# A change to a kernel

A Trainium2 kernel in Tile for eight cores. Each change is traced through the code before it is run; then its result is given, and at the end why.

## The reference

~~~python
import numpy as np
import jax
import jax.numpy as jnp
def _softmax(x, axis=-1):
    return jax.nn.softmax(x, axis=axis)
def _gelu(x):
    return jax.nn.gelu(x, approximate=True)
def _silu(x):
    return jax.nn.silu(x)
def _sigmoid(x):
    return jax.nn.sigmoid(x)
def _layernorm(x, axis=-1, eps=1e-05):
    m = jnp.mean(x, axis=axis, keepdims=True)
    v = jnp.var(x, axis=axis, keepdims=True)
    return (x - m) / jnp.sqrt(v + eps)
def _scatter_add(tgt, idx, src, axis=0):
    return tgt.at[idx].add(src)
def _segment_sum(src, seg, n):
    return jax.ops.segment_sum(src, seg, n)
kernel_name = 'mk_xattn_ffn_d1_seqx_r8_118266'
def setup_float32(seed: int=0):
    np.random.seed(seed)
    _w = jnp.asarray
    def _rec_inputs():
        import jax
        import jax.numpy as jnp
        _rk = jax.random.key(0)
        x = 7.22e-05 + 1 * jax.random.normal(jax.random.fold_in(_rk, 1), (4, 512, 128), jnp.float32)
        _lenS = 512 - jax.random.randint(jax.random.fold_in(_rk, 7), (4,), 0, max(1, 512 // 4) + 1, jnp.int32)
        _lenS2 = 77 - jax.random.randint(jax.random.fold_in(_rk, 8), (4,), 0, max(1, 77 // 4) + 1, jnp.int32)
        _ctx_1024P = jax.random.normal(jax.random.fold_in(_rk, 11), (4, 16, 128), jnp.float32)
        _ctx_1024c = jax.random.dirichlet(jax.random.fold_in(_rk, 511), 0.3 * jnp.ones((16,), jnp.float32), (4, 77))
        _ctx_1024t = jnp.einsum('bsk,bkd->bsd', _ctx_1024c, _ctx_1024P)
        _ctx_1024t = _ctx_1024t * jax.lax.rsqrt(jnp.mean(jnp.square(_ctx_1024t)) + 1e-12) * 0.953939
        ctx_1024 = 4.13588e-05 + 0.999923 * (_ctx_1024t + 0.3 * jax.random.normal(jax.random.fold_in(_rk, 611), (4, 77, 128), jnp.float32))
        return (x, ctx_1024)
    x, ctx_1024 = _rec_inputs()
    def _L0_xattn_setup():
        import jax, jax.numpy as jnp
        import numpy as np
        B, NQ, NK = (4, 256, 256)
        QDIM = CDIM = 128
        H, DH = (16, 64)
        SCALE = DH ** (-0.5)
        WSTD = 0.02
        key = jax.random.key(0)
        ks = jax.random.split(key, 6)
        inner = H * DH
        return {'x': jax.random.normal(ks[0], (B, NQ, QDIM), dtype=jnp.float32), 'context': jax.random.normal(ks[1], (B, NK, CDIM), dtype=jnp.float32), 'Wq': jax.random.normal(ks[2], (inner, QDIM), dtype=jnp.float32) * WSTD, 'Wk': jax.random.normal(ks[3], (inner, CDIM), dtype=jnp.float32) * WSTD, 'Wv': jax.random.normal(ks[4], (inner, CDIM), dtype=jnp.float32) * WSTD, 'Wo': jax.random.normal(ks[5], (QDIM, inner), dtype=jnp.float32) * WSTD, 'bo': jnp.zeros((QDIM,), dtype=jnp.float32)}
    _L0_xattn_all = _L0_xattn_setup()
    _L0_xattn_in = {k: v for k, v in _L0_xattn_all.items() if k in ('Wq', 'Wk', 'Wv', 'Wo', 'bo')}
    del _L0_xattn_all
    def _L0_ffn_setup():
        import jax, jax.numpy as jnp
        import numpy as np
        N_EMBD = 128
        NUM_EXPERTS = 8
        TOP_K = 2
        D_FF = 4 * N_EMBD
        B, S = (4, 256)
        key = jax.random.key(0)
        ks = jax.random.split(key, 7)
        scale = lambda fan_in: 1.0 / np.sqrt(fan_in)
        x = jax.random.normal(ks[0], (B, S, N_EMBD), dtype=jnp.float32)
        W_router = jax.random.normal(ks[1], (N_EMBD, NUM_EXPERTS), dtype=jnp.float32) * scale(N_EMBD)
        b_router = jnp.zeros((NUM_EXPERTS,), dtype=jnp.float32)
        W1 = jax.random.normal(ks[2], (NUM_EXPERTS, N_EMBD, D_FF), dtype=jnp.float32) * scale(N_EMBD)
        b1 = jnp.zeros((NUM_EXPERTS, D_FF), dtype=jnp.float32)
        W2 = jax.random.normal(ks[3], (NUM_EXPERTS, D_FF, N_EMBD), dtype=jnp.float32) * scale(D_FF)
        b2 = jnpp = jnp.zeros((NUM_EXPERTS, N_EMBD), dtype=jnp.float32)
        return {'x': x, 'W_router': W_router, 'b_router': b_router, 'W1': W1, 'b1': b1, 'W2': W2, 'b2': b2}
    _L0_ffn_all = _L0_ffn_setup()
    _L0_ffn_in = {k: v for k, v in _L0_ffn_all.items() if k in ('W_router', 'b_router', 'W1', 'b1', 'W2', 'b2')}
    del _L0_ffn_all
    return {'x': x, 'ctx_1024': ctx_1024, 'L0_xattn_Wq': _L0_xattn_in['Wq'], 'L0_xattn_Wk': _L0_xattn_in['Wk'], 'L0_xattn_Wv': _L0_xattn_in['Wv'], 'L0_xattn_Wo': _L0_xattn_in['Wo'], 'L0_xattn_bo': _L0_xattn_in['bo'], 'L0_ffn_W_router': _L0_ffn_in['W_router'], 'L0_ffn_b_router': _L0_ffn_in['b_router'], 'L0_ffn_W1': _L0_ffn_in['W1'], 'L0_ffn_b1': _L0_ffn_in['b1'], 'L0_ffn_W2': _L0_ffn_in['W2'], 'L0_ffn_b2': _L0_ffn_in['b2']}
def reference_float32(x, ctx_1024, L0_xattn_Wq, L0_xattn_Wk, L0_xattn_Wv, L0_xattn_Wo, L0_xattn_bo, L0_ffn_W_router, L0_ffn_b_router, L0_ffn_W1, L0_ffn_b1, L0_ffn_W2, L0_ffn_b2):
    import jax
    import jax.numpy as jnp
    def _L0_xattn_ref(x, context, Wq, Wk, Wv, Wo, bo):
        import jax, jax.numpy as jnp
        import numpy as np
        B, NQ, NK = (4, 256, 256)
        QDIM = CDIM = 128
        H, DH = (16, 64)
        SCALE = DH ** (-0.5)
        WSTD = 0.02
        b, nq, _ = x.shape
        nk = context.shape[1]
        q = (x @ Wq.T).reshape(b, nq, H, DH)
        k = (context @ Wk.T).reshape(b, nk, H, DH)
        v = (context @ Wv.T).reshape(b, nk, H, DH)
        sim = jnp.einsum('bihd,bjhd->bhij', q, k) * SCALE
        attn = jax.nn.softmax(sim, axis=-1)
        out = jnp.einsum('bhij,bjhd->bihd', attn, v).reshape(b, nq, H * DH)
        return out @ Wo.T + bo
    def _L0_ffn_ref(x, W_router, b_router, W1, b1, W2, b2):
        import jax, jax.numpy as jnp
        import numpy as np
        N_EMBD = 128
        NUM_EXPERTS = 8
        TOP_K = 2
        D_FF = 4 * N_EMBD
        B, S = (4, 256)
        Bv, Sv, D = x.shape
        flat_x = x.reshape(-1, D)
        T = flat_x.shape[0]
        logits = flat_x @ W_router + b_router
        top_vals, top_idx = jax.lax.top_k(logits, TOP_K)
        neg_inf = jnp.full_like(logits, -jnp.inf)
        sparse_logits = neg_inf.at[jnp.arange(T)[:, None], top_idx].set(top_vals)
        router_weights = jax.nn.softmax(sparse_logits, axis=-1)
        final_output = jnp.zeros_like(flat_x)
        for e in range(NUM_EXPERTS):
            expert_mask = jnp.any(top_idx == e, axis=-1)
            h = jax.nn.relu(flat_x @ W1[e] + b1[e])
            y = h @ W2[e] + b2[e]
            w = router_weights[:, e] * expert_mask.astype(x.dtype)
            final_output = final_output + y * w[:, None]
        return final_output.reshape(Bv, Sv, D)
    x = x + _L0_xattn_ref(_layernorm(x, axis=-1), ctx_1024, L0_xattn_Wq, L0_xattn_Wk, L0_xattn_Wv, L0_xattn_Wo, L0_xattn_bo)
    x = x + _L0_ffn_ref(_layernorm(x, axis=-1), L0_ffn_W_router, L0_ffn_b_router, L0_ffn_W1, L0_ffn_b1, L0_ffn_W2, L0_ffn_b2)
    return x
_drawn_inputs = setup_float32
def setup_float32(seed=0):
    import zlib
    import numpy as np
    out = dict(_drawn_inputs(seed))
    spreads = {'L0_xattn_bo': (0.0, 0.1),
     'L0_ffn_b_router': (0.0, 0.1),
     'L0_ffn_b1': (0.0, 0.1),
     'L0_ffn_b2': (0.0, 0.1)}
    factors = {'L0_xattn_Wq': 4.093, 'L0_xattn_Wk': 4.397}
    for name, (base, spread) in spreads.items():
        noise = np.random.default_rng([zlib.crc32(name.encode()), seed]).standard_normal(out[name].shape)
        drawn = base * np.exp(spread * noise) if base else spread * noise
        out[name] = jnp.asarray(drawn.astype(out[name].dtype))
    for name, factor in factors.items():
        out[name] = (out[name] * factor).astype(out[name].dtype)
    return out
def setup_inputs():
    return {k: jnp.asarray(v).astype(jnp.bfloat16) for k, v in setup_float32(0).items()}
def reference(**inputs):
    out = reference_float32(**{k: v.astype(jnp.float32) for k, v in inputs.items()})
    return jax.tree.map(lambda v: v.astype(jnp.bfloat16), out)
~~~

## The kernel

This version passes the check below.

~~~python
import concourse.tile as tile
import concourse.bass as bass
from concourse import mybir
from concourse.libnrt import PhysicalAddress, get_dma_mask_from_physical, logical_to_physical_core_id
from concourse.masks import make_identity
BF = mybir.dt.bfloat16
F32 = mybir.dt.float32
U32 = mybir.dt.uint32
I32 = mybir.dt.int32
ALU = mybir.AluOpType
ACTF = mybir.ActivationFunctionType
H, DH, NK, E, FC = 16, 64, 77, 8, 4
KA = 128 - NK
KB = NK - KA
NCH = 10
ROWS = H * NK
PAIRS = [(q2 * 4 + g, q2, g, g // 2, 2 * q2 + g % 2) for q2 in range(2) for g in range(4)]
SCALE = DH ** -0.5
NORM2 = 780.0
SAFE = 0x3E000000
ORDER = """
ch0 sq1:P xt0 sq2:A xt1 xT0:D sc02 sc00 vt1:D vm1 xT1:A xe02 vt0:D hi0 xr0:D sc01 sq0:P xe00 wf0:P xe01 sc12
vm2 vm0 ve0:A ve1:D ve2:D wm0 ps0 su00 su01 wm2 wx0:A wx2:A wf1:D wm1 re01 wf3:D pv01 oc01 pv00 re00 rn0 sp01
sp00 wf2:P wx1:D om01 oc00 om00 sc11 pn0 ok0 sc10 ps1 pj01 pj00 wf4:D wf7:P xe12 re11 wf5:D xe11 xe10 su10 vr0
fl0 ln0 su11 rn1 xb0:A rx0 sd0 pv11 oc11 pv10 re10 T0 sp11 es0 lg0 mx0 ix0 oh0 sp10 ye0:A om11 f0_3_0 f0_1_0
f0_2_0 pj11 oc10 wf6:P ex0 de0:D r0_3_0:A r0_1_0:A f0_4_0 r0_2_0:A om10 pj10 vr1 f0_0_0 ln1 g0_3 u0 w00 wb0:P
tu0 mc0:D f0_6_0 g0_2 r0_4_0:D wT0:D g0_1 wg0:P y0_3:D xb1:A rx1 lg1 mi0 sd1 r0_0_0:A y0_2:D mx1 ix1 T1 ex1
de1:P y0_1:D g0_4 oh1 ye1:A y0_4:D f0_5_0 g0_0 w01 f1_0_0 f1_2_0 u1 ba0:A a0_0:D r0_5_0:A r0_6_0:A f1_3_0 wb1:P
tu1 mc1:A f1_1_0 r1_0_0:D wT1:A r1_2_0:D r1_1_0:A f0_7_0 mi1 ba1:D wg1:P r1_3_0:A g1_0 f1_5_0 a0_1:P g1_1
a1_0:D a1_1:D f1_4_0 g1_2 r0_7_0:A g1_3 r1_4_0:A a1_2:D f1_6_0 g0_5 g1_4 a0_2:P r1_5_0:A a0_3:P a1_3:D f1_7_0
r1_6_0:A a0_4:P g1_5 r1_7_0:A g0_6 a0_5:D g1_6 g0_7 a1_4:D a1_5:D a0_6:D a1_6:D s0_7_0 g1_7 s1_7_1
"""
def input_shard_spec():
    return {
        "x": (("core_a", "core_b"), "hbm", None),
        "ctx_1024": (("core_a", "core_b"), None, None),
    }
def to_first(arm, rank):
    base = arm.logical - arm.logical % 8
    src, dst = (logical_to_physical_core_id(base + r, arm.node_id_4) for r in (rank, 0))
    return PhysicalAddress.from_phys(dst, node_id=arm.node_id_4), get_dma_mask_from_physical(src, dst)
def kernel(tc, ins, outs):
    nc = tc.nc
    out = outs[0]
    PE, ACT, DVE, POOL = mybir.EngineType.PE, mybir.EngineType.Activation, mybir.EngineType.DVE, mybir.EngineType.Pool
    with (
        tc.sbuf_pool(name="sb", bufs=1) as sb,
        tc.sbuf_pool(name="wk", bufs=2) as wk,
        tc.sbuf_pool(name="ff", bufs=8) as ff,
        tc.psum_pool(name="ps", bufs=6) as pp,
        tc.psum_pool(name="pa", bufs=2) as ppa,
        tc.manual_schedule(engines={PE, ACT, DVE, POOL}),
    ):
        def ps32():
            return pp.tile([128, 512], F32, name="ps")
        def ps16():
            return pp.tile([128, 1024], BF, name="ps")
        ones = sb.tile([128, 128], BF, name="ones")
        nc.vector.memset(ones[:], 1.0)
        wsrc = sb.tile([128, 512], BF, name="wsrc")
        nc.vector.memset(wsrc[:], 0.0)
        wps = ppa.tile([128, 512], F32, name="pa")
        def warm(n, cols=512):
            for _ in range(n):
                nc.tensor.matmul(wps[:, :cols], lhsT=ones[:], rhs=wsrc[:, :cols], start=True, stop=True)
        x_sb = sb.tile([128, 2, 128], BF, name="x_sb")
        wk_sb = sb.tile([128, 4, 2, 128], BF, name="wk_sb")
        wq_sb = sb.tile([128, 4, 2, 128], BF, name="wq_sb")
        wv_sb = sb.tile([128, 4, 2, 128], BF, name="wv_sb")
        wo_sb = sb.tile([128, 1024], BF, name="wo_sb")
        ctx_sb = sb.tile([NK, 128], BF, name="ctx_sb")
        boT = sb.tile([128, 1], BF, name="boT")
        brb = sb.tile([128, 8], BF, name="brb")
        b2P = sb.tile([128, 128], BF, name="b2P")
        w1_sb = sb.tile([128, E, 512], BF, name="w1_sb")
        w1_raw = sb.tile([128, E, 512], BF, name="w1_raw")
        w1_last = sb.tile([128, E, 512], BF, name="w1_last")
        w2_sb = sb.tile([128, E, 4, 128], BF, name="w2_sb")
        ident = sb.tile([128, 128], BF, name="ident")
        make_identity(nc, ident[:])
        cwr = sb.tile([128, 145], BF, name="cwr")
        wr_sb = sb.tile([128, 8], BF, name="wr_sb")
        def wview(k):
            return ins[k][:, :].rearrange("(g p k) c -> p g k c", g=4, p=128)
        nc.vector.memset(b2P[:], 0.0)
        nc.sync.dma_start(out=wk_sb[:, 0:2], in_=wview("L0_xattn_Wk")[:, 0:2])
        nc.scalar.dma_start(out=ctx_sb[:], in_=ins["ctx_1024"][0, :, :])
        nc.scalar.preload_act_table_set("natural_log_exp_and_others")
        nc.sync.dma_start(out=wk_sb[:, 2:4], in_=wview("L0_xattn_Wk")[:, 2:4])
        nc.sync.dma_start(out=x_sb[:], in_=ins["x"][0, :, :].rearrange("(p t) d -> p t d", p=128))
        nc.sync.dma_start(out=wq_sb[:], in_=wview("L0_xattn_Wq"))
        nc.sync.dma_start(out=wv_sb[:], in_=wview("L0_xattn_Wv"))
        nc.sync.dma_start(out=wo_sb[:], in_=ins["L0_xattn_Wo"][:, :])
        nc.sync.dma_start(out=wr_sb[:], in_=ins["L0_ffn_W_router"][:, :])
        nc.sync.dma_start(out=boT[:], in_=ins["L0_xattn_bo"][:].unsqueeze(1))
        for e0, e1 in ((0, 2), (2, 4), (4, 6), (6, 8)):
            w1v = ins["L0_ffn_W1"][e0:e1, :, :].rearrange("e d f -> d e f")
            nc.sync.dma_start(out=w1_raw[0:127, e0:e1, :], in_=w1v[0:127])
            nc.sync.dma_start(out=w1_last[0:127, e0:e1, :], in_=w1v[127:128].broadcast_to([127, e1 - e0, 512]))
        nc.sync.dma_start(out=w1_sb[127:128, :, :], in_=ins["L0_ffn_b1"][:, :].unsqueeze(0))
        nc.sync.dma_start(out=brb[:], in_=ins["L0_ffn_b_router"][:].unsqueeze(0).broadcast_to([128, 8]))
        nc.sync.dma_start(out=b2P[0:8, :], in_=ins["L0_ffn_b2"][:, :])
        for e0, e1 in ((0, 4), (4, 8)):
            nc.sync.dma_start(out=w2_sb[:, e0:e1, :, :], in_=ins["L0_ffn_W2"][e0:e1, :, :].rearrange("e (p c) d -> p e c d", p=128))
        eps = sb.tile([128, 1], F32, name="eps")
        zc = sb.tile([128, 128 + NK + 128], BF, name="zc")
        zr = sb.tile([128, 2, 2, 2, 32], BF, name="zr")
        kp = sb.tile([128, NCH * 128], BF, name="kp")
        sq = sb.tile([128, NCH * 128], BF, name="sq")
        wgb = [sb.tile([128, 128], BF, name=f"wgb{t}") for t in range(2)]
        v_main = sb.tile([128, 8, 128], BF, name="v_main")
        v_rest = sb.tile([128, 8, 128], BF, name="v_rest")
        selL = sb.tile([128, NCH, 16], BF, name="selL")
        nc.vector.memset(eps[:], 1e-5)
        nc.vector.memset(zc[:], 0.0)
        nc.vector.memset(zr[:], 0.0)
        nc.vector.memset(selL[:], 0.0)
        nc.vector.memset(kp[:, 1024:], 0.0)
        nc.vector.memset(v_rest[:, :, 0:64], 0.0)
        ynT = sb.tile([128, 2, 128], BF, name="ynT")
        head = sb.tile([128, 2], BF, name="head")
        nc.gpsimd.memset(head[:], 1.0)
        nc.gpsimd.affine_select(out=head[:, 0:1], in_=head[:, 0:1], compare_op=ALU.is_ge, fill=0.0, base=NK - 1, pattern=[[0, 1]], channel_multiplier=-1)
        nc.gpsimd.affine_select(out=head[:, 1:2], in_=head[:, 1:2], compare_op=ALU.is_ge, fill=0.0, base=-NK, pattern=[[0, 1]], channel_multiplier=1)
        sflat = selL[:].rearrange("p c m -> p (c m)")
        for par in range(2):
            nc.gpsimd.tensor_copy(out=sflat[:, par * 8 : par * 8 + 7 * 17 + 1 : 17], in_=head[:, par : par + 1].broadcast_to([128, 8]))
        for P, q2, g, r, i in PAIRS:
            nc.gpsimd.memset(selL[32 * i : 32 * i + KB, 8 + r, 8 + P : 9 + P], 1.0)
        for t in range(2):
            nc.gpsimd.memset(wgb[t][:], 0.0)
        every = sb.tile([128, 7, 256], BF, name="every")
        iota8 = sb.tile([128, E], F32, name="iota8")
        for e in range(E):
            nc.gpsimd.memset(iota8[:, e : e + 1], float(e))
        boB = sb.tile([128, 128], BF, name="boB")
        nc.gpsimd.tensor_scalar(out=cwr[:, 0:128], in0=ident[:], scalar1=-1.0 / 128, scalar2=None, op0=ALU.add)
        nc.gpsimd.memset(cwr[:, 136:137], 1.0 / 128)
        nc.gpsimd.memset(every[:], 0.0)
        def evac(eng, out, in_):
            if eng is ACT:
                nc.scalar.copy(out=out, in_=in_)
            else:
                nc.vector.tensor_copy(out=out, in_=in_)
        def stats_a(src):
            st = wk.tile([128, 6], F32, name="st")
            nc.vector.bn_stats(out=st[:], in_=src)
            return st
        warm(4)
        xnT = sb.tile([128, 2, 128], BF, name="xnT")
        xrT = sb.tile([128, 2, 128], BF, name="xrT")
        xn = sb.tile([128, 2, 128], BF, name="xn")
        wkT = sb.tile([128, 1024], BF, name="wkT")
        wvT = sb.tile([128, 4, 8, 32], BF, name="wvT")
        kT = sb.tile([128, 4, 2, NK], BF, name="kT")
        pk = [ps16(), ps16()]
        pc = ppa.tile([128, 1024], BF, name="pa")
        pvt = ps16()
        pxt = pc[:, 128:640]
        pkt = [ps32(), ps32()]
        def wk_t(i):
            nc.tensor.transpose(out=pk[i // 4][:, i % 4 * 128 : (i % 4 + 1) * 128], in_=wk_sb[:, i // 2, i % 2, :], identity=ident[:])
        def wv_t(i):
            nc.tensor.transpose(out=pvt[:, i * 128 : (i + 1) * 128], in_=wv_sb[:, i // 2, i % 2, :], identity=ident[:])
        def kt_mm(hf):
            for i in range(4):
                nc.tensor.matmul(pkt[hf][:, i * NK : (i + 1) * NK], lhsT=wkT[:, (hf * 4 + i) * 128 : (hf * 4 + i + 1) * 128], rhs=zc[:, 128 : 128 + NK], start=True, stop=True)
        def kt_evac(hf, eng):
            evac(eng, kT[:, hf * 2 : hf * 2 + 2].rearrange("p g k j -> p (g k j)"), pkt[hf][:, : 4 * NK])
        for i in range(4):
            wk_t(i)
        nc.tensor.transpose(out=pc[:, :NK], in_=ctx_sb[:], identity=ident[:NK, :NK])
        for i in range(4, 8):
            wk_t(i)
        evac(DVE, wkT[:, :512], pk[0][:, :512])
        nc.vector.tensor_copy(out=zc[:, 128 : 128 + NK], in_=pc[:, :NK])
        mv1 = sb.tile([128, 2, 2], F32, name="mv1")
        rs1 = sb.tile([128, 2], F32, name="rs1")
        lnv1 = sb.tile([128, 2], F32, name="lnv1")
        xc = sb.tile([128, 2, 128], F32, name="xc")
        st = stats_a(x_sb[:, 0, :])
        evac(DVE, wkT[:, 512:], pk[1][:, :512])
        nc.vector.bn_aggr(out=mv1[:, 0, :], in_=st[:])
        st = stats_a(x_sb[:, 1, :])
        nc.vector.bn_aggr(out=mv1[:, 1, :], in_=st[:])
        nc.gpsimd.tensor_tensor(out=xc[:], in0=x_sb[:], in1=mv1[:, :, 0:1].broadcast_to([128, 2, 128]), op=ALU.subtract)
        kt_mm(0)
        warm(1, 256)
        kt_mm(1)
        for t in range(2):
            nc.tensor.transpose(out=pxt[:, t * 128 : (t + 1) * 128], in_=x_sb[:, t, :], identity=ident[:])
        kt_evac(0, ACT)
        kt_evac(1, ACT)
        nc.scalar.activation(out=lnv1[:], in_=mv1[:, :, 1], func=ACTF.Ln, bias=eps[:])
        nc.scalar.activation(out=rs1[:], in_=lnv1[:], func=ACTF.Exp, scale=-0.5)
        for t in range(2):
            nc.gpsimd.tensor_tensor(out=xn[:, t, :], in0=xc[:, t, :], in1=rs1[:, t : t + 1].broadcast_to([128, 128]), op=ALU.mult)
        warm(1, 256)
        woX = sb.tile([128, 8, 137], BF, name="woX")
        bank = [ps32() for _ in range(4)]
        for g in range(4):
            for k in range(2):
                for q in range(4):
                    p = slice(32 * q, 32 * q + 32)
                    nc.tensor.matmul(bank[q][:, g * NK : (g + 1) * NK], lhsT=wq_sb[p, g, k, :], rhs=kT[p, g, k, :], start=(k == 0), stop=(k == 1), tile_position=(32 * q, 0))
        for i in range(8):
            wv_t(i)
        kmain = kp[:, 0:1024].rearrange("c (q g n) -> c q g n", q=2, g=4)
        krest = kp[:, 1024:].rearrange("c (r q s n) -> c q r s n", r=2, q=2, s=2)
        for q2, eng in ((0, DVE), (1, ACT)):
            ev = bank[2 * q2][:, : 4 * NK].rearrange("c (g j) -> c g j", g=4)
            od = bank[2 * q2 + 1][:, : 4 * NK].rearrange("c (g j) -> c g j", g=4)
            evac(eng, kmain[:, q2, :, NK:128], od[:, :, 0:KA])
            evac(eng, krest[:, q2, :, :, 0:KB], od[:, :, KA:].rearrange("c (r s) j -> c r s j", r=2))
            evac(eng, kmain[:, q2, :, 0:NK], ev)
        for s in range(2):
            nc.gpsimd.tensor_copy(out=zr[:, s, :, s, 0:KB], in_=zc[:, 128 + KA : 128 + NK].unsqueeze(1).broadcast_to([128, 2, KB]))
        nc.gpsimd.tensor_copy(out=boB[:], in_=boT[:].broadcast_to([128, 128]))
        et = sb.tile([128, 2, NCH, 128], BF, name="et")
        def w1_fold(eng, e):
            eng.tensor_tensor(out=w1_sb[0:127, e, :], in0=w1_raw[0:127, e, :], in1=w1_last[0:127, e, :], op=ALU.subtract)
        okb = sb.tile([128, NCH], F32, name="okb")
        okp = sb.tile([128, 1], BF, name="okp")
        esc = sb.tile([128, 1], F32, name="esc")
        wgt = sb.tile([128, 2, E], F32, name="wgt")
        oT = sb.tile([128, 2, 8, 128], BF, name="oT")
        wT = [sb.tile([128, 128], BF, name=f"wT{t}") for t in range(2)]
        res = sb.tile([128, 2, 128], BF, name="res")
        acc = sb.tile([128, 2, 128], F32, name="acc")
        pas, O, R, oc, pt, hT, rt = {}, {}, {}, {}, {}, {}, {}
        ONCE = "sq pn ok fl es xt xT sc xe vt vm ve xr ch hi wm wx wf".split()
        def run_once(k, t, q2, where):
            veng = nc.gpsimd if where == "P" else nc.vector
            eng = DVE if where == "D" else ACT
            if k == "sq":
                c = slice(512 * t, min(512 * t + 512, NCH * 128))
                if where == "A":
                    nc.scalar.activation(out=sq[:, c], in_=kp[:, c], func=ACTF.Square)
                else:
                    veng.tensor_tensor(out=sq[:, c], in0=kp[:, c], in1=kp[:, c], op=ALU.mult)
            elif k == "pn":
                pn = pt["pn"] = ps32()
                for c in range(NCH):
                    nc.tensor.matmul(pn[:, c : c + 1], lhsT=sq[:, c * 128 : (c + 1) * 128], rhs=ones[:, 0:1], start=True, stop=True)
            elif k == "xt":
                p = pt["xt", t] = pxt[:, 256:384] if t == 0 else ps16()[:, 0:128]
                nc.tensor.transpose(out=p, in_=xn[:, t, :], identity=ident[:])
            elif k == "xT":
                evac(eng, xnT[:, t, :], pt["xt", t])
            elif k == "ok":
                nc.vector.tensor_scalar(out=okb[:], in0=pt["pn"][:, :NCH], scalar1=NORM2, scalar2=1.0, op0=ALU.is_le, op1=ALU.min, accum_out=okp[:])
            elif k == "fl":
                nc.tensor.matmul(pt["pn"][:, 16:17], lhsT=ones[:], rhs=okp[:], start=True, stop=True)
            elif k == "es":
                nc.vector.tensor_scalar(out=esc[:], in0=pt["pn"][:, 16:17], scalar1=127.5, scalar2=SCALE, op0=ALU.is_ge, op1=ALU.mult)
            elif k == "sc":
                ps = pt["sc", t, q2] = ps32()
                for i, c in enumerate(range(8, 10) if q2 == 2 else range(4 * q2, 4 * q2 + 4)):
                    nc.tensor.matmul(ps[:, i * 128 : (i + 1) * 128], lhsT=kp[:, c * 128 : (c + 1) * 128], rhs=xnT[:, t, :], start=True, stop=True)
            elif k == "xe":
                n = 2 if q2 == 2 else 4
                nc.scalar.activation(out=et[:, t, 4 * q2 : 4 * q2 + n, :].rearrange("j m i -> j (m i)"), in_=pt["sc", t, q2][:, : n * 128], func=ACTF.Exp, scale=SCALE)
            elif k == "vt":
                evac(eng, wvT[:].rearrange("c (v w) i r -> c i v w r", w=2)[:, :, :, t, :], pvt[:].rearrange("c (i v w r) -> c i v w r", i=8, v=2, w=2)[:, :, :, t, :])
            elif k == "vm":
                heads = wvT[:].rearrange("c (q w) i r -> c q w (i r)", w=2)
                ps = pt["vm", t] = ps32()
                if t < 2:
                    nc.tensor.matmul(ps[:], lhsT=zc[:, 128:256] if t == 0 else zc[:, KA : KA + 128], rhs=heads[:, :, t, :], start=True, stop=True)
                else:
                    for s in range(2):
                        nc.tensor.matmul(ps[:, s * 256 : (s + 1) * 256], lhsT=zr[:, s].rearrange("c q t n -> c (q t n)"), rhs=heads[:, :, 1, :].rearrange("c q (h s n) -> c q h s n", h=2, s=2)[:, :, :, s, :], start=True, stop=True)
            elif k == "ve":
                ps = pt["vm", t]
                if t < 2:
                    evac(eng, v_main[:, :, 64 * t : 64 * t + 64].rearrange("p s (r k) -> p s k r", k=2), ps[:].rearrange("p (s k r) -> p s k r", s=8, k=2))
                else:
                    for s in range(2):
                        evac(eng, v_rest[:, s::2, 64:128].rearrange("p s (r k) -> p s k r", k=2), ps[:, s * 256 : (s + 1) * 256].rearrange("p (s k r) -> p s k r", s=4, k=2))
            elif k == "xr":
                evac(eng, xrT[:].rearrange("p t i -> p (t i)"), pxt[:, 0:256])
            elif k == "ch":
                nc.tensor.matmul(wps[:, 0:8], lhsT=cwr[:, 0:128], rhs=wr_sb[:], start=True, stop=True)
            elif k == "hi":
                nc.vector.tensor_copy(out=cwr[:, 128:136], in_=wps[:, 0:8])
                nc.vector.tensor_tensor(out=cwr[:, 137:145], in0=wps[:, 0:8], in1=cwr[:, 128:136], op=ALU.subtract)
            elif k == "wm":
                p = pt["wm", t] = ps32()
                for i, a in enumerate(range(3 * t, min(3 * t + 3, 8))):
                    nc.tensor.matmul(p[:, i * 137 : (i + 1) * 137], lhsT=wo_sb[:, a * 128 : (a + 1) * 128], rhs=cwr[:, 0:137], start=True, stop=True)
            elif k == "wx":
                n = min(3, 8 - 3 * t)
                evac(eng, woX[:, 3 * t : 3 * t + n, :].rearrange("p a o -> p (a o)"), pt["wm", t][:, 0 : n * 137])
            else:
                w1_fold(veng, t)
        def run(name, first):
            name, _, where = name.partition(":")
            if "_" in name:
                cell_step(name[0], name[1:].split("_"), where)
                return
            k, t = name[:2], int(name[2 if name[:1] != "u" and name[:1] != "T" else 1])
            if name[0] in "uT":
                k = name[0]
            q2 = int(name[3]) if len(name) > 3 else 0
            veng = nc.gpsimd if where == "P" else nc.vector
            if k in ONCE:
                if first:
                    run_once(k, t, q2, where)
            elif k == "ps":
                pa = pas[t] = ppa.tile([128, 512], F32, name="pa")
                nc.tensor.matmul(pa[:, 0:137], lhsT=boB[:], rhs=cwr[:, 0:137], start=True, stop=False, skip_group_check=True)
                nc.tensor.matmul(pa[:, 0:137], lhsT=xrT[:, t, :], rhs=cwr[:, 0:137], start=False, stop=False, skip_group_check=True)
                for lhsT in (boB[:], xrT[:, t, :]):
                    nc.tensor.matmul(pa[:, 128:136], lhsT=lhsT, rhs=cwr[:, 137:145], start=False, stop=False, skip_group_check=True)
            elif k in ("pv", "re"):
                new = (t, q2) not in O
                if new:
                    O[t, q2] = ps32()
                w = slice(64 * q2, 64 * q2 + 64)
                for g in range(4):
                    o = O[t, q2][:, g * 128 : (g + 1) * 128]
                    if k == "pv":
                        nc.tensor.matmul(o, lhsT=v_main[:, 4 * q2 + g, :], rhs=et[:, t, 4 * q2 + g, :], start=(new and g == 0), stop=not new, skip_group_check=True)
                    else:
                        nc.tensor.matmul(o, lhsT=v_rest[w, 4 * q2 + g, :], rhs=et[w, t, 8 + g // 2, :], start=(new and g == 0), stop=not new, skip_group_check=True, tile_position=(64 * q2, 0))
            elif k == "su":
                for c in (8, 9, 0, 1, 2, 3) if q2 == 0 else (4, 5, 6, 7):
                    nc.tensor.matmul(pas[t][:, 144:160], lhsT=et[:, t, c, :], rhs=selL[:, c, :], start=False, stop=(c == 7), skip_group_check=True)
            elif k == "rn":
                rn = pt["rn", t] = wk.tile([128, 16], BF, name="rn")
                with nc.allow_low_precision("1 / sum to bf16, like the attention weights"):
                    nc.vector.reciprocal(out=rn[:], in_=pas[t][:, 144:160])
            elif k == "sp":
                rb = R[t, q2] = ps32()
                for g in range(4):
                    for par in range(2):
                        h = par * 8 + 4 * q2 + g
                        nc.tensor.matmul(rb[64 * par : 64 * par + 64, g * 128 : (g + 1) * 128], lhsT=pt["rn", t][:, h : h + 1].broadcast_to([128, 64]), rhs=ident[:], start=True, stop=True, tile_position=(0, 64 * par))
            elif k == "oc":
                oc[t, q2] = ff.tile([128, 512], F32, name="oc")
                nc.scalar.copy(out=oc[t, q2][:], in_=O.pop((t, q2))[:])
            elif k == "om":
                nc.vector.tensor_tensor(out=oT[:, t, 4 * q2 : 4 * q2 + 4, :].rearrange("p g i -> p (g i)"), in0=R[t, q2][:], in1=oc[t, q2][:], op=ALU.mult)
            elif k == "pj":
                for g in range(4):
                    nc.tensor.matmul(pas[t][:, 0:137], lhsT=oT[:, t, 4 * q2 + g, :], rhs=woX[:, 2 * g + q2, :], start=False, stop=False, skip_group_check=True)
            elif k == "xb":
                pt["xb", t] = wk.tile([128, 128], BF, name="xb")
                evac(DVE if where == "D" else ACT, pt["xb", t][:, 0:127], pas[t][:, 0:127])
            elif k == "vr":
                pt["vr", t] = wk.tile([128, 1], F32, name="vr")
                nc.scalar.activation(out=wk.tile([128, 128], BF, name="vrs")[:], in_=pas[t][:, 0:128], func=ACTF.Square, accum_out=pt["vr", t][:])
            elif k == "ln":
                pt["ln", t] = wk.tile([128, 1], F32, name="lnv")
                nc.scalar.activation(out=pt["ln", t][:], in_=pt["vr", t][:], func=ACTF.Ln, scale=1.0 / 128, bias=eps[:])
            elif k == "sd":
                nc.scalar.activation(out=pt["xb", t][:, 127:128], in_=pt["ln", t][:], func=ACTF.Exp, scale=0.5)
            elif k == "rx":
                pt["rs", t] = wk.tile([128, 1], F32, name="rs")
                nc.scalar.activation(out=pt["rs", t][:], in_=pt["ln", t][:], func=ACTF.Exp, scale=-0.5)
            elif k == "mc":
                pt["mc", t] = wk.tile([128, 1], F32, name="mc")
                evac(DVE if where == "D" else ACT, pt["mc", t][:], pas[t][:, 136:137])
            elif k == "T":
                pt["T", t] = ps16()
                nc.tensor.transpose(out=pt["T", t][:, 0:128], in_=pt["xb", t][:], identity=ident[:])
            elif k == "ye":
                evac(DVE if where == "D" else ACT, ynT[:, t, :], pt["T", t][:, 0:128])
            elif k == "lg":
                rt["lg", t] = wk.tile([128, E], F32, name="lg")
                nc.vector.scalar_tensor_tensor(out=rt["lg", t][:], in0=pas[t][:, 128:136], scalar=pt["rs", t][:], in1=brb[:], op0=ALU.mult, op1=ALU.add)
            elif k == "mx":
                rt["m8", t] = wk.tile([128, 8], F32, name="m8")
                nc.vector.max(out=rt["m8", t][:], in_=rt["lg", t][:])
            elif k == "ix":
                rt["ix", t] = wk.tile([128, 8], U32, name="ix")
                nc.vector.max_index(out=rt["ix", t][:], in_max=rt["m8", t][:], in_values=rt["lg", t][:])
            elif k == "oh":
                rt["oh", t] = wk.tile([128, 2, E], F32, name="oh")
                nc.vector.tensor_tensor(out=rt["oh", t][:], in0=iota8[:].unsqueeze(1).broadcast_to([128, 2, E]), in1=rt["ix", t][:, 0:2].unsqueeze(2).broadcast_to([128, 2, E]), op=ALU.is_equal)
            elif k == "ex":
                rt["ex", t] = wk.tile([128, 1], F32, name="ex")
                m8 = rt["m8", t]
                nc.scalar.activation(out=rt["ex", t][:], in_=m8[:, 0:1], func=ACTF.Exp, bias=m8[:, 1:2], scale=-1.0)
            elif k == "de":
                rt["de", t] = wk.tile([128, 1], F32, name="den")
                veng.tensor_scalar(out=rt["de", t][:], in0=rt["ex", t][:], scalar1=1.0, scalar2=None, op0=ALU.add)
            elif k == "u":
                rt["u", t] = wk.tile([128, E], F32, name="u")
                nc.vector.scalar_tensor_tensor(out=rt["u", t][:], in0=rt["oh", t][:, 1, :], scalar=rt["ex", t][:], in1=rt["oh", t][:, 0, :], op0=ALU.mult, op1=ALU.add)
            elif k == "w0":
                rt["w0", t] = wk.tile([128, 1], F32, name="w0")
                nc.vector.reciprocal(out=rt["w0", t][:], in_=rt["de", t][:])
            elif k == "wg":
                veng.tensor_scalar(out=wgt[:, t, :], in0=rt["u", t][:], scalar1=rt["w0", t][:], scalar2=pt["rs", t][:], op0=ALU.mult, op1=ALU.mult)
            elif k == "wb":
                veng.tensor_scalar(out=wgb[t][:, 0:E], in0=rt["u", t][:], scalar1=rt["w0", t][:], scalar2=None, op0=ALU.mult)
            elif k == "tu":
                pt["tu", t] = ps16()
                nc.tensor.transpose(out=pt["tu", t][:, 0:128], in_=wgb[t][:], identity=ident[:])
            elif k == "wT":
                evac(DVE if where == "D" else ACT, wT[t][:], pt["tu", t][:, 0:128])
            elif k == "mi":
                nc.tensor.matmul(pas[t][:, 0:128], lhsT=wT[t][:], rhs=b2P[:], start=False, stop=True, skip_group_check=True)
            elif k == "ba":
                if where == "D":
                    nc.vector.tensor_scalar(out=acc[:, t, :], in0=pas[t][:, 0:128], scalar1=pt["mc", t][:], scalar2=None, op0=ALU.add)
                else:
                    nc.scalar.activation(out=acc[:, t, :], in_=pas[t][:, 0:128], func=ACTF.Identity, bias=pt["mc", t][:])
            else:
                raise ValueError(name)
        def cell_step(k, parts, where):
            ts, e, x = [int(t) for t in parts[0]], int(parts[1]), int(parts[2]) if len(parts) > 2 else 0
            n = len(ts)
            tt = slice(ts[0], ts[0] + n)
            if k == "f":
                w1v = w1_sb[:, e, :].rearrange("d (p c) -> d c p", c=4)
                ph = pt["f", n, ts[0], e, x] = ps32()
                for i in range(4 // n):
                    nc.tensor.matmul(ph[:, i * n * 128 : (i + 1) * n * 128], lhsT=w1v[:, x * 2 + i, :], rhs=ynT[:, tt, :].rearrange("c t i -> c (t i)"), start=True, stop=True)
            elif k == "r":
                h = ff.tile([128, 512], BF, name=f"hT{x}")
                ph = pt["f", n, ts[0], e, x]
                if where == "D":
                    nc.vector.tensor_scalar(out=h[:], in0=ph[:], scalar1=0.0, scalar2=None, op0=ALU.max)
                else:
                    nc.scalar.activation(out=h[:], in_=ph[:], func=ACTF.Relu)
                for j, t in enumerate(ts):
                    for i in range(4 // n):
                        hT[t, e, x * 2 + i] = h[:, (i * n + j) * 128 : (i * n + j + 1) * 128]
            elif k == "g":
                py = pt["g", n, ts[0], e] = ps32()
                for j, t in enumerate(ts):
                    for c in range(FC):
                        nc.tensor.matmul(py[:, j * 128 : (j + 1) * 128], lhsT=hT[t, e, c], rhs=w2_sb[:, e, c, :], start=(c == 0), stop=(c == FC - 1))
            elif k == "y":
                py = pt["g", n, ts[0], e]
                yw = pt["y", n, ts[0], e] = ff.tile([128, 2, 128], F32, name="yw")[:, :n, :]
                if where == "D":
                    nc.vector.tensor_tensor(out=yw, in0=py[:, : n * 128].rearrange("p (t d) -> p t d", t=n), in1=wgt[:, tt, e : e + 1].broadcast_to([128, n, 128]), op=ALU.mult)
                else:
                    for j, t in enumerate(ts):
                        nc.scalar.activation(out=yw[:, j, :], in_=py[:, j * 128 : (j + 1) * 128], func=ACTF.Copy, scale=wgt[:, t, e : e + 1])
            elif k == "a" and where == "P":
                nc.gpsimd.tensor_tensor(out=acc[:, tt, :], in0=acc[:, tt, :], in1=pt["y", n, ts[0], e], op=ALU.add)
            elif k in "as":
                for t in ts if k == "a" else [x]:
                    o = ts.index(t) * 128
                    dst = res[:, t, :] if k == "s" and LAST[t] == (tuple(ts), e) else acc[:, t, :]
                    nc.vector.scalar_tensor_tensor(out=dst, in0=pt["g", n, ts[0], e][:, o : o + 128], scalar=wgt[:, t, e : e + 1], in1=acc[:, t, :], op0=ALU.mult, op1=ALU.add)
            else:
                raise ValueError(k)
        LAST = {}
        for word in ORDER.split():
            if word[0] == "s" and "_" in word:
                ts, e, t = word[1:].split("_")
                LAST[int(t)] = tuple(int(c) for c in ts), int(e)
        def shifted_scores():
            selT = sb.tile([128, NCH * 128], BF, name="selT")
            nc.vector.memset(selT[:], 0.0)
            for c0 in (0, 5):
                pt = ps16()
                for c in range(c0, c0 + 5):
                    nc.tensor.transpose(out=pt[:16, (c - c0) * 128 : (c - c0 + 1) * 128], in_=selL[:, c, :], identity=ident[:])
                nc.vector.tensor_copy(out=selT[:16, c0 * 128 : (c0 + 5) * 128], in_=pt[:16, :640])
            for t in range(2):
                mx = wk.tile([128, H], F32, name="mx")
                for q2 in range(2):
                    ps = ps32()
                    nc.tensor.matmul(ps[:], lhsT=xnT[:, t, :], rhs=kp[:, q2 * 512 : (q2 + 1) * 512], start=True, stop=True)
                    p3 = ps[:].rearrange("p (g n) -> p g n", g=4)
                    nc.vector.tensor_reduce(out=mx[:, q2 * 4 : q2 * 4 + 4], in_=p3[:, :, 0:NK], axis=mybir.AxisListType.X, op=ALU.max)
                    nc.vector.tensor_reduce(out=mx[:, 8 + q2 * 4 : 12 + q2 * 4], in_=p3[:, :, NK:128], axis=mybir.AxisListType.X, op=ALU.max)
                ps = ps32()
                nc.tensor.matmul(ps[:, 0:256], lhsT=xnT[:, t, :], rhs=kp[:, 1024:], start=True, stop=True)
                mr = wk.tile([128, 8], F32, name="mr")
                nc.vector.tensor_reduce(out=mr[:], in_=ps[:, 0:256].rearrange("p (m n) -> p m n", n=32)[:, :, 0:KB], axis=mybir.AxisListType.X, op=ALU.max)
                mo = mx[:, 8:16].rearrange("p (q r s) -> p q r s", q=2, r=2)
                nc.vector.tensor_tensor(out=mo, in0=mo, in1=mr[:].rearrange("p (r q s) -> p q r s", r=2, q=2), op=ALU.max)
                nm = wk.tile([128, 2, 128], BF, name="nm")
                nc.vector.memset(nm[:], 0.0)
                nc.vector.tensor_scalar(out=nm[:, 0, 0:H], in0=mx[:], scalar1=-1.0, scalar2=None, op0=ALU.mult)
                nc.vector.scalar_tensor_tensor(out=nm[:, 1, 0:H], in0=mx[:], scalar=-1.0, in1=nm[:, 0, 0:H], op0=ALU.mult, op1=ALU.subtract)
                pt = ps16()
                for k in range(2):
                    nc.tensor.transpose(out=pt[:, k * 128 : (k + 1) * 128], in_=nm[:, k, :], identity=ident[:])
                nmT = wk.tile([128, 256], BF, name="nmT")
                nc.vector.tensor_copy(out=nmT[:], in_=pt[:, :256])
                for m in range(NCH):
                    rows = slice(m * 128, m * 128 + 128)
                    ps = ps32()
                    nc.tensor.matmul(ps[:, 0:128], lhsT=kp[:, rows], rhs=xnT[:, t, :], start=True, stop=False)
                    for k in range(2):
                        nc.tensor.matmul(ps[:, 0:128], lhsT=selT[:, rows], rhs=nmT[:, k * 128 : (k + 1) * 128], start=False, stop=(k == 1))
                    nc.scalar.activation(out=et[:, t, m, :], in_=ps[:, 0:128], func=ACTF.Exp, scale=SCALE)
        def main(first):
            for name in ORDER.split():
                run(name, first)
        main(True)
        ok = nc.values_load(esc[0:1, 0:1].bitcast(I32), min_val=0, max_val=1 << 30, skip_runtime_bounds_check_because="only compared")
        with tc.If(ok != SAFE):
            shifted_scores()
            main(False)
        view = out[:, :, :].flatten().rearrange("(r p f) -> p r f", r=8, p=128)
        mine = res[:].rearrange("p t d -> p (t d)")
        with tc.collective(replica_groups=[list(range(8))], shared_outs=[every[:]], sems=1) as cc:
            (recv,) = cc.sems
            for arm in tc.SwitchCoreId([POOL]):
                rank = arm.logical % 8
                if rank == 0:
                    cc.wait_entry_barrier(synchronizes=[])
                    cc.wait_inc(recv, sum(bin(to_first(arm, r)[1]).count("1") for r in range(1, 8)), acquire=[every[:]])
                else:
                    first, mask = to_first(arm, rank)
                    cc.remote_dma(every[:, rank - 1, :], mine, remote_sem=recv, pid=first.pnc, routing_id=first.rid, dma_engine_mask=mask)
        nc.scalar.dma_start(out=view[:, 0, :], in_=mine)
        nc.sync.dma_start(out=view[:, 1:8, :], in_=every[:])
~~~

## The check

Each version is built for the chip and then run in the instruction-level simulator with its race detector on. The run must end, and the outputs must be finite and agree with the reference within bounds. A version can fail by a data race, a semaphore race, a deadlock, NaN or inf, wrong values, a read of memory that it has not written, or a refusal by the build. The simulator fills memory that was never written with NaN and refuses most reads of bytes that still belong to an earlier tile. Tile gives a tile its slot at its first write; tiles of one tag take their slots in the order in which the code first writes them, while other ready work may be reordered; a deadlock over slots is found when the kernel is built.

## Change 1, to the kernel above

~~~diff
--- before.py
+++ after.py
@@ -313,16 +313,18 @@
                 for lhsT in (boB[:], xrT[:, t, :]):
                     nc.tensor.matmul(pa[:, 128:136], lhsT=lhsT, rhs=cwr[:, 137:145], start=False, stop=False, skip_group_check=True)
             elif k in ("pv", "re"):
-                new = (t, q2) not in O
-                if new:
-                    O[t, q2] = ps32()
-                w = slice(64 * q2, 64 * q2 + 64)
+                fresh = [q for q in ((q2,) if k == "pv" else (0, 1)) if (t, q) not in O]
+                for q in fresh:
+                    O[t, q] = ps32()
                 for g in range(4):
-                    o = O[t, q2][:, g * 128 : (g + 1) * 128]
-                    if k == "pv":
-                        nc.tensor.matmul(o, lhsT=v_main[:, 4 * q2 + g, :], rhs=et[:, t, 4 * q2 + g, :], start=(new and g == 0), stop=not new, skip_group_check=True)
-                    else:
-                        nc.tensor.matmul(o, lhsT=v_rest[w, 4 * q2 + g, :], rhs=et[w, t, 8 + g // 2, :], start=(new and g == 0), stop=not new, skip_group_check=True, tile_position=(64 * q2, 0))
+                    for q in (q2,) if k == "pv" else (0, 1):
+                        o = O[t, q][:, g * 128 : (g + 1) * 128]
+                        start = q in fresh and g == 0
+                        if k == "pv":
+                            nc.tensor.matmul(o, lhsT=v_main[:, 4 * q + g, :], rhs=et[:, t, 4 * q + g, :], start=start, stop=(q == 1), skip_group_check=True)
+                        else:
+                            w = slice(64 * q, 64 * q + 64)
+                            nc.tensor.matmul(o, lhsT=v_rest[w, 4 * q + g, :], rhs=et[w, t, 8 + g // 2, :], start=start, stop=(q == 0), skip_group_check=True, tile_position=(64 * q, 0))
             elif k == "su":
                 for c in (8, 9, 0, 1, 2, 3) if q2 == 0 else (4, 5, 6, 7):
                     nc.tensor.matmul(pas[t][:, 144:160], lhsT=et[:, t, c, :], rhs=selL[:, c, :], start=False, stop=(c == 7), skip_group_check=True)
~~~

### Trace

**1. The hunk.** There is one hunk, in the branch `elif k in ("pv", "re")` of `run`.
- `new` becomes a list `fresh`. For `pv` it covers the single `q2`; for `re` it covers q = 0 and 1.
- `re` now issues matmuls for both halves, interleaved by q, into `O[t, 0]` and `O[t, 1]`. These are tiles of tag `ps`: six slots, one PSUM bank each.
- `start` is per q. `stop` becomes `q == 1` for `pv` and `q == 0` for `re`.
- `ORDER` is not in the diff, nor are `oc` and `sp`.

**2. Which tokens reach the branch.** For t = 0, `ORDER` holds `re01 wf3:D pv01 oc01 pv00 re00 rn0 sp01 sp00 wf2:P wx1:D om01 oc00 om00`. For t = 1 it holds `re11`, then `pv11 oc11 pv10 re10`, and later `oc10`. Each t therefore calls `re` twice. The old code served one q per call; the new code ignores `q2` for `re` and serves both each time. Is the second call harmless?

**3. t = 0 by hand.**
- `re01`: `O` is empty for t = 0, so `fresh = [0, 1]`. Two banks are taken. At g = 0 each gets `start=True`; g = 1..3 write disjoint columns with the bits clear, so they overwrite. Both banks now hold rest(q).
- `pv01`: `(0,1)` is in `O`, so `fresh = []`. The main part adds, and `O[0,1]` = rest(1) + main(1).
- `oc01`: `O.pop((t, q2))` copies that sum out. It is correct, and the key is gone.
- `pv00`: `(0,0)` is in `O`, so there is no start. `O[0,0]` = rest(0) + main(0), already complete.
- `re00`: `(0,0)` is in `O`; `(0,1)` was popped. So `fresh = [1]`. For q = 0, `start = q in fresh and g == 0` is False on all four g, so `v_rest[0:64, g, :]` times `et[0:64, 0, 8 + g // 2, :]` is added again. `O[0,0]` = main(0) + 2·rest(0). For q = 1 a new bank receives rest(1).
- `oc00` copies main(0) + 2·rest(0) into `oc[0,0]`.

The Trainium skill's PSUM page says that a matmul without `first_mm` accumulates where the written bit is set. The bits of that bank are set by `re01`, and nothing clears them, since `start` in another bank touches only that bank's zero region. So the second addition is real.

**4. t = 1.** `re11` makes both tiles, `pv11 oc11` consume q = 1, and `pv10` completes q = 0. `re10` then adds rest(0) again and creates a second `O[1,1]`. `oc10` copies the doubled sum.

**5. Does something cancel the doubling?** The denominator is `su`, which adds `et` chunks 8, 9 and 0..3, then 4..7, each once into `pas[t][:, 144:160]`. `rn` inverts that and `sp` broadcasts it, so the normaliser counts the rest keys once. `om` multiplies `R` by `oc`. Nothing subtracts, so the doubling stays.

**6. How large is it?** `KA = 51` and `KB = 26`. The rest holds keys 51..76 of the second head of each pair: columns 0..63 of `v_rest` are zero and columns 64..127 carry the values. With q2 = 0, four of the sixteen heads are hit, in every row. Each gains about 26/77 of its weighted value sum. `Wv` and `Wo` have spread 0.02, so a value is about 0.2. A rough estimate of the projected error is 0.01 to 0.02 per element on x of order 1. That also shifts router logits, so some tokens close to a top-2 tie take another expert, and those rows change by tenths. This is above bf16 rounding of the kernel's own intermediates, and it is systematic. The bounds themselves are not printed.

**7. Do the leftover tiles run the slots dry?** The second `O[0,1]` and `O[1,1]` are not popped in `main(True)`. Their next access is `re01`/`re11` in `main(False)` inside the `If`, so each holds a `ps` slot that long: five slots remain after `re00`, four after `re10`. Tight places:
- `sp00`: sc12, wm1, `O[0,0]`, the leftover, sp01, sp00 make 6. This fits.
- `re11`: `xe12` has freed sc12; leftover, sc11, pn, sc10 and two new tiles make 6. This fits.
- `sp10`: pn is freed by `es0`; two leftovers, `O[1,0]`, T0, sp11, sp10 make 6.
- `f0_2_0`: with T0 and sp11 freed by `ye0` and `om11`, it would be the seventh, beside two leftovers, `O[1,0]`, sp10, f0_3, f0_1. Its slot comes from `oc10`, an ACT copy that waits only for `re10`, earlier on PE. ACT can reach it while PE waits.

**8. The remaining tail with four slots.**
- `f0_6_0` is a fifth beside f0_4, f0_0, g0_3, tu0. `r0_4_0:D` frees f0_4, since DVE is behind only `u0 w00 mc0`, none of which needs a later matmul.
- `g0_2` gets tu0's slot from `wT0:D`. `g0_1` gets g0_3's from `y0_3:D`, whose `wg0:P` needs only u0, w0 and rs.
- `f1_2_0` gets one from `r0_5`/`r0_6` on ACT or from `a0_0:D`, the latter after `ba0`, whose `mi0` is already issued.
- `f1_1_0` follows `r1_0_0:D`. `g1_5` follows `a0_5:D`, whose g0_5 is written earlier.

No cycle closes. In `main(False)` the leftovers are reused or held, and four slots suffice for `O[t,0]`, a new leftover, sp01 and sp00.

**9. Legality and conflicts of the interleave.** Row tiles (0, 0) and (64, 0) now alternate. They write `O[t,0]` and `O[t,1]`, two live tiles in separate banks, so the PSUM rule against different row tiles in one bank is kept. Operand partitions 0..63 and 64..127 match the tile positions. `et[0:64, t, 8:10]` comes from `xe02`/`xe12` and `v_rest[0:64]` from `ve2` and the memset, all before the first `re` of that t. The last write before each `oc` carries `stop=True`: `pv01` for q = 1 and `re00` for q = 0. No read of unwritten bytes appears.

**10. Fallback path.** In `main(False)`, `re01` would also accumulate onto the leftover rest of q = 1. That path is not needed for the failure.

**11. Forecast.** The build should place the slots without a cycle, although two are pinned. The run should end with finite outputs. The fault certain on every schedule is rest(0) added twice, by `re01` and `re00` and by `re11` and `re10`, while `su` counts it once. Wrong values are expected. The remaining doubts are the unprinted bounds and the handling of tiles carried into the `If`.

Verdict before the run: it gives wrong values (chance of passing: 5 in 100).

### Result

The version gave wrong values.

~~~text
AssertionError: relative error 5.277019e-02 > 2e-2
assert 0.05277019327530167 < 0.02
~~~

## Trying a fix

Step 3, with step 4 for t = 1, found it: `re00` and `re10` repeat the q = 0 rest, giving relative error 0.05277 against 0.02. Each t needs one `re`; dropping the second tokens also removes the leftover tiles. `pv` then closes both halves, so `stop` follows.

~~~diff
--- before.py
+++ after.py
@@ -21,7 +21,7 @@
 ORDER = """
 ch0 sq1:P xt0 sq2:A xt1 xT0:D sc02 sc00 vt1:D vm1 xT1:A xe02 vt0:D hi0 xr0:D sc01 sq0:P xe00 wf0:P xe01 sc12
-vm2 vm0 ve0:A ve1:D ve2:D wm0 ps0 su00 su01 wm2 wx0:A wx2:A wf1:D wm1 re01 wf3:D pv01 oc01 pv00 re00 rn0 sp01
+vm2 vm0 ve0:A ve1:D ve2:D wm0 ps0 su00 su01 wm2 wx0:A wx2:A wf1:D wm1 re01 wf3:D pv01 oc01 pv00 rn0 sp01
 sp00 wf2:P wx1:D om01 oc00 om00 sc11 pn0 ok0 sc10 ps1 pj01 pj00 wf4:D wf7:P xe12 re11 wf5:D xe11 xe10 su10 vr0
-fl0 ln0 su11 rn1 xb0:A rx0 sd0 pv11 oc11 pv10 re10 T0 sp11 es0 lg0 mx0 ix0 oh0 sp10 ye0:A om11 f0_3_0 f0_1_0
+fl0 ln0 su11 rn1 xb0:A rx0 sd0 pv11 oc11 pv10 T0 sp11 es0 lg0 mx0 ix0 oh0 sp10 ye0:A om11 f0_3_0 f0_1_0
 f0_2_0 pj11 oc10 wf6:P ex0 de0:D r0_3_0:A r0_1_0:A f0_4_0 r0_2_0:A om10 pj10 vr1 f0_0_0 ln1 g0_3 u0 w00 wb0:P
 tu0 mc0:D f0_6_0 g0_2 r0_4_0:D wT0:D g0_1 wg0:P y0_3:D xb1:A rx1 lg1 mi0 sd1 r0_0_0:A y0_2:D mx1 ix1 T1 ex1
@@ -322,8 +322,8 @@
                         start = q in fresh and g == 0
                         if k == "pv":
-                            nc.tensor.matmul(o, lhsT=v_main[:, 4 * q + g, :], rhs=et[:, t, 4 * q + g, :], start=start, stop=(q == 1), skip_group_check=True)
+                            nc.tensor.matmul(o, lhsT=v_main[:, 4 * q + g, :], rhs=et[:, t, 4 * q + g, :], start=start, stop=True, skip_group_check=True)
                         else:
                             w = slice(64 * q, 64 * q + 64)
-                            nc.tensor.matmul(o, lhsT=v_rest[w, 4 * q + g, :], rhs=et[w, t, 8 + g // 2, :], start=start, stop=(q == 0), skip_group_check=True, tile_position=(64 * q, 0))
+                            nc.tensor.matmul(o, lhsT=v_rest[w, 4 * q + g, :], rhs=et[w, t, 8 + g // 2, :], start=start, stop=False, skip_group_check=True, tile_position=(64 * q, 0))
             elif k == "su":
                 for c in (8, 9, 0, 1, 2, 3) if q2 == 0 else (4, 5, 6, 7):
~~~

Each bank now receives rest once and main once, matching `su`, and both `O` entries are popped before `main(False)`. The new tile timing holds `O[t, 0]` from the first `re`, but `re11` needs only five `ps` slots beside sc11, pn and sc10. The failing version already carried more tiles without deadlock. A second fault hidden by the wrong values remains a small risk. Chance of passing: 95 in 100.

The patched version passed the check.

The pass confirms the repair; the patched version was not run on a chip. The patch cures the fault, keeps both halves interleaved in one call, and gives up only the redundant tokens. The `stop` edits were not tested alone. The forecast's "five `ps` slots beside sc11, pn and sc10" is wrong: these three and the two `O` tiles make five in all. Nothing printed shows whether `main(False)` ran.

## Why change 1 failed

The deciding rule is from the PSUM page of the Trainium skill: a matmul without `first_mm` accumulates where the written bit is set, even onto a sum that is already complete. Before the change, `w` and `O[t, q2]` limited each `re` call to its own half, so two calls per t were right. A chip would add the same surplus, by that page's rule (not run).

The trace in hindsight. Step 3 decided it, and step 5 showed that `su` does not cancel the surplus. One side claim in step 8 is false: "`g1_5` follows `a0_5:D`". `ORDER` puts `g1_5` before `a0_5:D`, and with f1_7, g0_5 and g1_4 live it takes the fourth of the four remaining slots, so it needs no release from there. The no-cycle finding survives: the run reached the output comparison. Step 6's size was a rough guess. Step 10's second fault, accumulation onto a leftover in `main(False)`, is real in the code but not shown by the message; the patched version pops every `O` tile and lacks it.

To carry over. When a step is widened to serve both halves in one call, count how often the schedule string still calls it, and check on the second call which accumulation tile is unstarted and which is already complete.
